# A change to a kernel

A Trainium2 kernel in raw Bass. Each change is traced through the code before it is run; then its result is given, and at the end why.

## The inputs

From the reference program:

~~~python
kernel_name = 'mk_metaformer_d1_conv_nhwc256_r4_55d271'
~~~

The reference program's inputs, by name, type and shape:

~~~text
x: float32 [1, 16, 128, 64]
L0_conv_ln_g: float32 [64]
L0_conv_ln_b: float32 [64]
L0_conv_Wq: float32 [64, 128]
L0_conv_Wkv: float32 [64, 256]
L0_conv_Wg: float32 [64, 128]
L0_conv_bg: float32 [128]
L0_conv_Wo: float32 [128, 64]
L0_conv_bo: float32 [64]
L0_ffn_Wr: float32 [64, 8]
L0_ffn_br: float32 [8]
L0_ffn_W1: float32 [8, 64, 128]
L0_ffn_b1: float32 [8, 128]
L0_ffn_W2: float32 [8, 128, 64]
L0_ffn_b2: float32 [8, 64]
L0_ffn_gamma: float32 [64]
L0_ffn_beta: float32 [64]
~~~

## The kernel

This version passes the check below. Parts that the changes do not touch are left out, as marked.

~~~python
from contextlib import ExitStack
import concourse.bass as bass
from concourse import mybir
F32 = mybir.dt.float32
F16 = mybir.dt.float16
U32 = mybir.dt.uint32
ALU = mybir.AluOpType
ACT = mybir.ActivationFunctionType
AX = mybir.AxisListType.X
ROWS, TOK, DIM = 16, 128, 64
HEADS, HD = 8, 16
INNER = HEADS * HD
EXPERTS, HID = 8, 128
TOKENS = ROWS * TOK
CHUNK = 4
CHUNKS = ROWS // CHUNK
EPS_OUTER, EPS_LN = 1e-6, 1e-5
CAPACITY = float(-(-TOKENS * 5 // (4 * EXPERTS)))
WSCALE = 64.0
SLOT, STACK = HD, 4 * HD
SHIFT = 3 * HD
QK = HEADS * STACK
K_AT = QK + SLOT
VCOLS = 32
STEPS = ROWS + 8
GATED_LATE = 4
GROUPS = ((0, 2), (2, 4), (4, 8), (8, 12), (12, 16))
GROUP_LOAD = (0, 0, 1, 2, 2)
LOADS = ((0, 4), (4, 8), (8, 16))
CHUNK_LOAD = (0, 1, 2, 2)
MOMENTS_AT, CENTER_AT, SCALE_AT = (0, 0, 0, 0, 1), (0, 0, 0, 1, 2), (0, 0, 1, 2, 3)
SPLIT_AT, TRANSPOSE_AT = (0, 0, 2, 3, 4), (0, 1, 3, 4, 5)
V_LNG, V_LNB, V_BG, V_BO, V_GAMMA, V_BETA, V_ALL = 0, 64, 128, 256, 320, 384, 448
W1_HIGH_AT, W1_LOW_AT = 2, 3
WARM_START, WARM_NORM, WARM_ROUTING = 6, 1, 5
def group_of(s):
    return next(g for g, (first, end) in enumerate(GROUPS) if first <= s < end)
def metaformer_kernel(nc, x, w, vectors, columns, w1, w2, b2, out):
    x_d = x.rearrange("p (s d) -> p s d", d=DIM)
    out_d = out.rearrange("p (s d) -> p s d", d=DIM)
    ctx = ExitStack()
    with ctx:
        def sb(name, shape, dt=F32):
            return ctx.enter_context(nc.sbuf_tensor(name, shape, dt))
        def sem(name):
            return ctx.enter_context(nc.semaphore(name))
# ... lines 47 to 61 left out
        gamma_b = vectors_b[:, V_GAMMA:V_GAMMA + DIM]
        beta_b = vectors_b[:, V_BETA:V_BETA + DIM]
        ident = sb("ident", [128, 128])
# ... lines 65 to 99 left out
        t_beta = sb("t_beta", [TOK, ROWS, DIM])
# ... lines 101 to 110 left out
        shares_b = sb("shares_b", [128, 2])
        b2_pick = sb("b2_pick", [TOK, 2, DIM])
        b2_part = sb("b2_part", [TOK, 2, DIM])
        b2_sel = sb("b2_sel", [TOK, DIM])
        w1_sel = sb("w1_sel", [2 * DIM, 2, 2, HID], F16)
        w2_sel = sb("w2_sel", [HID, 2, DIM])
        b1_sel = sb("b1_sel", [HID, 2])
        hid = sb("hid", [HID, 2, TOKENS])
        tn_b2 = sb("tn_b2", [TOK, ROWS, DIM])
        z = sb("z", [TOK, ROWS, DIM])
        stats3 = sb("stats3", [TOK, ROWS, 6])
        mv3 = sb("mv3", [TOK, ROWS, 2])
        rstd3 = sb("rstd3", [TOK, ROWS])
        zc = sb("zc", [TOK, ROWS, DIM])
        zn = sb("zn", [TOK, ROWS, DIM])
        zg = sb("zg", [TOK, ROWS, DIM])
        res = sb("res", [TOK, ROWS, DIM])
        bank = [ctx.enter_context(nc.psum_tensor(f"bank{i}", [128, 512], F32)) for i in range(8)]
        B_PROJ, B_TQK, B_S1, B_S2, B_U, B_UT = 0, 1, 2, 4, 6, 7
# ... lines 130 to 135 left out
        u_p = bank[B_U][:, 0:2 * TOK].rearrange("c (a q) -> c a q", a=2)
        ut_p = bank[B_UT][:, 0:2 * TOK].rearrange("q (h c) -> q h c", h=HEADS)
        y_p = bank[B_U][:, 2 * TOK:2 * TOK + DIM]
        x_tp_p = bank[B_U][:, 0:256].bitcast(F16).rearrange("c (s t) -> c s t", s=CHUNK)
        tn_tp_p = [bank[B_S1 + c][:, 0:256].bitcast(F16).rearrange("c (s t) -> c s t", s=CHUNK)
                   for c in range(CHUNKS)]
        mean_p = bank[B_TQK][0:DIM, 0:1]
        logits_p = bank[B_PROJ][0:1, 0:EXPERTS]
        shares_p = bank[7][:, 0:2]
        z_p = [bank[c][:, 0:CHUNK * DIM].rearrange("t (s d) -> t s d", s=CHUNK) for c in range(CHUNKS)]
        ld = {n: sem(f"loaded_{n}") for n in ("x0", "x1", "x2", "w", "vectors", "columns", "w1", "w2", "b2")}
        pool_order = sem("pool_order")
        dve_order = sem("dve_order")
        consts = sem("consts")
        ident_ok = sem("ident_ok")
        buffers_ok = sem("buffers_ok")
        w_hi_ok, w_lo_ok = sem("w_hi_ok"), sem("w_lo_ok")
        w1_hi_ok, w1_split_ok = sem("w1_hi_ok"), sem("w1_split_ok")
        mv_ok, rstd_ok, scaled_ok, xn_ok = sem("mv_ok"), sem("rstd_ok"), sem("scaled_ok"), sem("xn_ok")
# ... lines 155 to 166 left out
        exp_done = [sem("exp_even_done"), sem("exp_odd_done")]
        pv_done, u_copied, ut_done, ut_read = sem("pv_done"), sem("u_copied"), sem("ut_done"), sem("ut_read")
        og_ok, ogt_done, ogt_copied = sem("og_ok"), sem("ogt_done"), sem("ogt_copied")
        wo_done, t_ok = sem("wo_done"), sem("t_ok")
        mean_done, mean_ok, logits_done = sem("mean_done"), sem("mean_ok"), sem("logits_done")
        r_max, r_exp, top_i_ok = sem("r_max"), sem("r_exp"), sem("top_i_ok")
        shares_ok, shares_done, shares_b_ok = sem("shares_ok"), sem("shares_done"), sem("shares_b_ok")
        w1_sel_ok, b1_sel_ok, w2_sel_ok = sem("w1_sel_ok"), sem("b1_sel_ok"), sem("w2_sel_ok")
        fc1_done, gelu_done, fc2_done = sem("fc1_done"), sem("gelu_done"), sem("fc2_done")
        tn_b2_ok, t_beta_ok = sem("tn_b2_ok"), sem("t_beta_ok")
        z_ok, mv3_ok, rstd3_ok, zg_ok, zn_ok = sem("z_ok"), sem("mv3_ok"), sem("rstd3_ok"), sem("zg_ok"), sem("zn_ok")
        zg_pool_ok = sem("zg_pool_ok")
        stats3_ok, zc_ok = sem("stats3_ok"), sem("zc_ok")
        res_ok = [sem(f"res{c}_ok") for c in range(CHUNKS)]
        stored = sem("stored")
        block = ctx.enter_context(nc.Block())
        WIDE = [TOK, CHUNK, DIM]
        def live(s):
            return 0 <= s < ROWS
        def stack_slots(b, q_slot, k_slot):
            first = q_slot * SLOT
            apart = K_AT + (k_slot - q_slot) * SLOT
            v = stack[:, b, first:first + 2 * apart].rearrange("t (a c) -> t a c", a=2)
            return v[:, :, 0:QK].rearrange("t a (h c) -> t a h c", c=STACK)[:, :, :, 0:SLOT]
        def pair(b, which, p):
            first = which * K_AT + 2 * STACK * p
            return stack[:, b, first:first + 2 * STACK]
        @block.sync
        def _(sp):
            def load_x(n):
                r = slice(*LOADS[n])
                sp.dma_start(x_all[:, r, :], x_d[:, r, :]).then_inc(ld[f"x{n}"], 16)
            load_x(0)
            sp.dma_start(w_in[:, :], w).then_inc(ld["w"], 16)
            load_x(1)
            load_x(2)
            sp.dma_start(columns_in[:, :], columns).then_inc(ld["columns"], 16)
            sp.dma_start(w1_in[:, :, :], w1.rearrange("d (e f) -> d e f", e=EXPERTS)).then_inc(ld["w1"], 16)
            sp.dma_start(w2_in[:, :, :], w2.rearrange("f (e d) -> f e d", e=EXPERTS)).then_inc(ld["w2"], 16)
            sp.dma_start(b2_b[:, :, :], b2.unsqueeze(0).broadcast_to([TOK, EXPERTS, DIM])).then_inc(ld["b2"], 16)
            for c in range(CHUNKS - 1):
                r = slice(c * CHUNK, (c + 1) * CHUNK)
                sp.wait_ge(res_ok[c], 1)
                sp.dma_start(out_d[:, r, :], res[:, r, :]).then_inc(stored, 16)
            sp.wait_ge(stored, 16 * CHUNKS)
        @block.scalar
        def _(act):
            act.dma_start(vectors_b[:, :], vectors.broadcast_to([TOK, V_ALL])).then_inc(ld["vectors"], 16)
            act.wait_ge(consts, 2)
            nc.scalar.activation(table_warm[:, :], neg_half[:, 0:1], ACT.Exp)
            def high_x(c):
                r = slice(*GROUPS[c])
                act.wait_ge(xn_ok, c + 1)
                nc.scalar.activation(x_split[:, r, 0, :], xn[:, r, :], ACT.Copy).then_inc(x_hi_ok, 1)
            def copy_x_t(c):
                act.wait_ge(x_tp, c + 1)
                first, end = GROUPS[c]
                nc.scalar.activation(x_t[:, first:end, :], x_tp_p[:, 0:end - first, :], ACT.Copy).then_inc(x_t_ok, 1)
            def projections(s):
                b = s % 4
                act.wait_ge(proj_done, s + 1)
                if s >= 4:
                    act.wait_ge(split_ok, s - 3)
                    act.wait_ge(gate_ok, s - 3)
                    act.wait_ge(tq2_done, s - 3)
                qk = proj_p[:, 0:2 * INNER].rearrange("t (a h c) -> t a h c", a=2, h=HEADS)
                nc.scalar.activation(stack_slots(b, 0, 0), qk, ACT.Copy, scale=1 / WSCALE)
# ... lines 234 to 236 left out
                if s >= 4:
                    act.wait_ge(pv_done, s - 3)
                nc.scalar.activation(v_aug[:, b, :, 0:HD],
                                     proj_p[:, 3 * INNER:4 * INNER].rearrange("t (h c) -> t h c", h=HEADS),
                                     ACT.Copy, scale=1 / WSCALE).then_inc(proj_copied, 1)
            def gates(s):
                b = s % 4
                act.wait_ge(gate_ok, s + 1)
                if s >= 4:
                    act.wait_ge(ut_read, s - 3)
                nc.scalar.activation(th[:, b, :], gate[:, b, :], ACT.Tanh, scale=0.5).then_inc(tanh_done, 1)
            def probabilities(s, a):
                act.wait_ge(s2_done[a], s + 1)
                if s >= 2:
                    act.wait_ge(pv_done, s - 1)
                nc.scalar.activation(prob[:, s % 2, a], s2_p[a], ACT.Exp, scale=HD ** -0.5).then_inc(exp_done[a], 1)
            def outputs(s):
                b = s % 2
                act.wait_ge(pv_done, s + 1)
                if s >= 2:
                    act.wait_ge(ut_done, s - 1)
                nc.scalar.activation(u_sb[:, b], u_p, ACT.Copy).then_inc(u_copied, 1)
            def gated(s):
                b = s % 2
                act.wait_ge(ogt_done, s + 1)
                if s >= 2:
                    act.wait_ge(wo_done, s - 1)
                nc.scalar.activation(og_t[:, b, :], ogt_p, ACT.Copy).then_inc(ogt_copied, 1)
            def high_w1(e):
                act.wait_ge(ld["w1"], 16)
                nc.scalar.activation(w1_split[:, 0, e:e + 2], w1_in[:, e:e + 2, :], ACT.Copy, scale=WSCALE).then_inc(w1_hi_ok, 1)
            def high_t(c):
                r = slice(c * CHUNK, (c + 1) * CHUNK)
                act.wait_ge(tn_ok, c + 1)
                nc.scalar.activation(tn_split[:, r, 0, :], tn[:, r, :], ACT.Copy).then_inc(tn_hi_ok, 1)
            def copy_tn_t(c):
                act.wait_ge(tn_tp, c + 1)
                nc.scalar.activation(tn_t[:, c * CHUNK:(c + 1) * CHUNK, :], tn_tp_p[c], ACT.Copy).then_inc(tn_t_ok, 1)
            act.wait_ge(ld["w"], 16)
            nc.scalar.activation(w_hi[:, :], w_in[:, :], ACT.Copy, scale=WSCALE).then_inc(w_hi_ok, 1)
            high_x(0)
            copy_x_t(0)
# ... lines 279 to 306 left out
            def exponentials(n, src, width):
                act.wait_ge(r_max, n + 1)
                nc.scalar.activation(soft[0:1, n, 0:width], src, ACT.Exp, bias=soft_max[0:1, n:n + 1],
                                     accum_out=soft_sum[0:1, n:n + 1]).then_inc(r_exp, 1)
            high_t(3)
            exponentials(0, logits_p, EXPERTS)
            copy_tn_t(2)
            exponentials(1, capped[0:1, :], EXPERTS)
            copy_tn_t(3)
            exponentials(2, top_v[0:1, 0:2], 2)
            nc.scalar.activation(table_warm[:, :], neg_half[:, 0:1], ACT.Gelu)
            act.wait_ge(b1_sel_ok, 2)
            for c in range(CHUNKS):
                for j in range(2):
                    n = 2 * c + j
                    act.wait_ge(fc1_done, n + 1)
                    nc.scalar.activation(hid[:, j, c * 512:(c + 1) * 512], bank[n][:, :], ACT.Gelu,
                                         bias=b1_sel[:, j:j + 1], scale=1 / WSCALE).then_inc(gelu_done, 1)
            for c in range(CHUNKS - 1):
                if c < 2:
                    act.wait_ge(zg_pool_ok, c + 1)
                else:
                    act.wait_ge(zg_ok, 1)
                act.wait_ge(rstd3_ok, c + 1)
                for s in range(c * CHUNK, (c + 1) * CHUNK):
                    last = nc.scalar.activation(zn[:, s, :], zg[:, s, :], ACT.Copy, scale=rstd3[:, s:s + 1])
                last.then_inc(zn_ok, 1)
            r = slice((CHUNKS - 1) * CHUNK, ROWS)
            act.wait_ge(res_ok[CHUNKS - 1], 1)
            act.dma_start(out_d[:, r, :], res[:, r, :]).then_inc(stored, 16)
        @block.vector
        def _(dve):
            order = [0]
            def then_next(instruction):
                order[0] += 1
                instruction.then_inc(dve_order, 1)
                dve.wait_ge(dve_order, order[0])
            nc.vector.memset(ones[:, :], 1.0).then_inc(consts, 1)
            nc.vector.memset(neg_half[:, :], -0.5).then_inc(consts, 1)
            def wide(c):
                first, end = GROUPS[c]
                return slice(first, end), [TOK, end - first, DIM]
            def moments(c):
                rows = range(*GROUPS[c])
                dve.wait_ge(ld[f"x{GROUP_LOAD[c]}"], 16)
                for s in rows:
                    last = nc.vector.bn_stats(stats[:, s, :], x_all[:, s, :])
                then_next(last)
                for s in rows:
                    last = nc.vector.bn_aggr(mv[:, s, :], stats[:, s, :])
                last.then_inc(mv_ok, 1)
            def center_x(c):
                r, shape = wide(c)
                dve.wait_ge(mv_ok, c + 1)
                then_next(nc.vector.tensor_tensor(xn[:, r, :], x_all[:, r, :], mv[:, r, 0:1].broadcast_to(shape), ALU.subtract))
                dve.wait_ge(ld["vectors"], 16)
                nc.vector.tensor_tensor(xn[:, r, :], xn[:, r, :], lng_b.unsqueeze(1).broadcast_to(shape),
                                        ALU.mult).then_inc(scaled_ok, 1)
            def scale_x(c):
                r, shape = wide(c)
                dve.wait_ge(scaled_ok, c + 1)
                dve.wait_ge(rstd_ok, c + 1)
                then_next(nc.vector.tensor_tensor(xn[:, r, :], xn[:, r, :], rstd[:, r].unsqueeze(2).broadcast_to(shape), ALU.mult))
                nc.vector.tensor_tensor(xn[:, r, :], xn[:, r, :], lnb_b.unsqueeze(1).broadcast_to(shape),
                                        ALU.add).then_inc(xn_ok, 1)
            def low_x(c):
                r, _ = wide(c)
                dve.wait_ge(x_hi_ok, c + 1)
                nc.vector.tensor_tensor(x_split[:, r, 1, :], xn[:, r, :], x_split[:, r, 0, :], ALU.subtract).then_inc(x_split_ok, 1)
            def copy_stacks(s):
                b = s % 2
                dve.wait_ge(tqk_done, s + 1)
                if s >= 2:
                    for a in range(2):
                        dve.wait_ge(s2_done[a], s - 1)
                nc.vector.tensor_copy(qk_t[:, b], tqk_p).then_inc(tqk_copied, 1)
            def maxima(s):
                b = s % 4
                for a in range(2):
                    dve.wait_ge(s1_done[a], s + 1)
                    q = stack[:, b, 0:QK].rearrange("t (p a c) -> t p a c", p=4, a=2)
                    nc.vector.tensor_reduce(q[:, :, a, SHIFT], s1_p[a], AX, ALU.max, negate=True).then_inc(max_done[a], 1)
            def copy_q(s):
                b = s % 2
                dve.wait_ge(tq2_done, s + 1)
                if s >= 2:
                    for a in range(2):
                        dve.wait_ge(s2_done[a], s - 1)
                nc.vector.tensor_copy(q2_t[:, b], tq2_p).then_inc(tq2_copied, 1)
            def gate_outputs(s):
                b = s % 4
                dve.wait_ge(ut_done, s + 1)
                dve.wait_ge(tanh_done, s + 1)
                if s >= 4:
                    dve.wait_ge(og_ok, s - 3)
                nc.vector.reciprocal(rden[:, b, :], ut_p[:, :, HD])
                nc.vector.scalar_tensor_tensor(out=og1[:, b, :].rearrange("t (h c) -> t h c", h=HEADS),
                                               in0=th[:, b, :].rearrange("t (h c) -> t h c", h=HEADS), scalar=1.0,
                                               in1=ut_p[:, :, 0:HD], op0=ALU.add, op1=ALU.mult).then_inc(ut_read, 1)
            def residual(s):
                dve.wait_ge(wo_done, s + 1)
                dve.wait_ge(x_bo_ok, s // CHUNK + 1)
                nc.vector.tensor_tensor(t_all[:, s, :], y_p, x_bo[:, s, :], ALU.add).then_inc(t_ok, 1)
            def row_stats(s):
                dve.wait_ge(t_ok, s + 1)
                nc.vector.bn_stats(stats2[:, s, :], t_all[:, s, :]).then_inc(stats2_ok, 1)
            def row_moments(s):
                dve.wait_ge(stats2_ok, s + 1)
                nc.vector.bn_aggr(mv2[:, s, :], stats2[:, s, :]).then_inc(mv2_ok, 1)
            def norm_t(c):
                r = slice(c * CHUNK, (c + 1) * CHUNK)
                dve.wait_ge(mv2_ok, (c + 1) * CHUNK)
                nc.vector.tensor_tensor(tc[:, r, :], t_all[:, r, :], mv2[:, r, 0:1].broadcast_to(WIDE),
                                        ALU.subtract).then_inc(tc_ok, 1)
                dve.wait_ge(tc_ok, c + 1)
                dve.wait_ge(rstd2_ok, c + 1)
                nc.vector.tensor_tensor(tn[:, r, :], tc[:, r, :], rstd2[:, r].unsqueeze(2).broadcast_to(WIDE),
                                        ALU.mult).then_inc(tn_ok, 1)
            def low_w1(e):
                dve.wait_ge(w1_hi_ok, e // 2 + 1)
                nc.vector.scalar_tensor_tensor(out=w1_split[:, 1, e:e + 2], in0=w1_in[:, e:e + 2, :], scalar=WSCALE,
                                               in1=w1_split[:, 0, e:e + 2], op0=ALU.mult,
                                               op1=ALU.subtract).then_inc(w1_split_ok, 1)
            moments(0)
            center_x(0)
# ... lines 432 to 436 left out
            nc.vector.scalar_tensor_tensor(out=w_lo[:, :], in0=w_in[:, :], scalar=WSCALE, in1=w_hi[:, :],
                                           op0=ALU.mult, op1=ALU.subtract).then_inc(w_lo_ok, 1)
            scale_x(1)
            for t in range(STEPS):
# ... lines 441 to 471 left out
            dve.wait_ge(mean_done, 1)
            nc.vector.tensor_scalar(mean_col[:, :], mean_p, 1.0 / TOKENS, None, ALU.mult).then_inc(mean_ok, 1)
            dve.wait_ge(logits_done, 1)
            nc.vector.tensor_reduce(soft_max[0:1, 0:1], logits_p, AX, ALU.max, negate=True).then_inc(r_max, 1)
# ... lines 476 to 483 left out
            then_next(nc.vector.max(top_v[0:1, :], weights[0:1, :]))
            nc.vector.tensor_scalar(soft_max[0:1, 2:3], top_v[0:1, 0:1], -1.0, None, ALU.mult).then_inc(r_max, 1)
            nc.vector.max_index(top_i[0:1, :], top_v[0:1, :], weights[0:1, :]).then_inc(top_i_ok, 1)
            dve.wait_ge(top_i_ok, 1)
# ... lines 488 to 493 left out
            then_next(nc.vector.reciprocal(soft_inv[0:1, 2:3], soft_sum[0:1, 2:3]))
            nc.vector.tensor_scalar(shares[0:1, :], soft[0:1, 2, 0:2], soft_inv[0:1, 2:3], None, ALU.mult).then_inc(shares_ok, 1)
            dve.wait_ge(shares_done, 1)
            nc.vector.tensor_copy(shares_b[:, :], shares_p).then_inc(shares_b_ok, 1)
            dve.wait_ge(shares_b_ok, 1)
            dve.wait_ge(ld["w2"], 16)
            for j in range(2):
                nc.vector.tensor_scalar(w2_sel[:, j, :], w2_in[:, bass.ds(expert[j], 1), :].rearrange("f e d -> f (e d)"),
                                        shares_b[:, j:j + 1], None, ALU.mult).then_inc(w2_sel_ok, 1)
            def add_z(c):
                r = slice(c * CHUNK, (c + 1) * CHUNK)
                dve.wait_ge(fc2_done, c + 1)
                dve.wait_ge(tn_b2_ok, c + 1)
                nc.vector.tensor_tensor(z[:, r, :], z_p[c], tn_b2[:, r, :], ALU.add).then_inc(z_ok, 1)
            def stats_z(c):
                dve.wait_ge(z_ok, c + 1)
                for s in range(c * CHUNK, (c + 1) * CHUNK):
                    last = nc.vector.bn_stats(stats3[:, s, :], z[:, s, :])
                last.then_inc(stats3_ok, 1)
            def moments_z(c):
                dve.wait_ge(stats3_ok, c + 1)
                for s in range(c * CHUNK, (c + 1) * CHUNK):
                    last = nc.vector.bn_aggr(mv3[:, s, :], stats3[:, s, :])
                last.then_inc(mv3_ok, 1)
            def center_z(c):
                r = slice(c * CHUNK, (c + 1) * CHUNK)
                dve.wait_ge(mv3_ok, c + 1)
                nc.vector.tensor_tensor(zc[:, r, :], z[:, r, :], mv3[:, r, 0:1].broadcast_to(WIDE), ALU.subtract).then_inc(zc_ok, 1)
            def weight_z(c):
                r = slice(c * CHUNK, (c + 1) * CHUNK)
                dve.wait_ge(zc_ok, c + 1)
                dve.wait_ge(ld["vectors"], 16)
                nc.vector.tensor_tensor(zg[:, r, :], zc[:, r, :], gamma_b.unsqueeze(1).broadcast_to(WIDE),
                                        ALU.mult).then_inc(zg_ok, 1)
            for c in range(CHUNKS):
                add_z(c)
                stats_z(c)
                if c == 3:
                    weight_z(2)
                moments_z(c)
                center_z(c)
            weight_z(CHUNKS - 1)
            c = CHUNKS - 2
            r = slice(c * CHUNK, (c + 1) * CHUNK)
            dve.wait_ge(t_beta_ok, CHUNKS)
            dve.wait_ge(zn_ok, CHUNKS - 1)
            nc.vector.tensor_tensor(res[:, r, :], zn[:, r, :], t_beta[:, r, :], ALU.add).then_inc(res_ok[c], 1)
            c = CHUNKS - 1
            dve.wait_ge(rstd3_ok, c + 1)
            dve.wait_ge(zg_ok, 2)
            for s in range(c * CHUNK, ROWS):
                last = nc.vector.scalar_tensor_tensor(out=res[:, s, :], in0=zg[:, s, :], scalar=rstd3[:, s:s + 1],
                                                      in1=t_beta[:, s, :], op0=ALU.mult, op1=ALU.add)
            last.then_inc(res_ok[c], 1)
        @block.gpsimd
        def _(pool):
            order = [0]
            def then_next(instruction):
                order[0] += 1
                instruction.then_inc(pool_order, 1)
                pool.wait_ge(pool_order, order[0])
            def power(c, mv_, rstd_, scale, eps, rstd_sem):
                r = slice(*c)
                then_next(nc.gpsimd.tensor_scalar(rstd_[:, r], mv_[:, r, 1], scale, eps, ALU.mult, ALU.add))
                nc.gpsimd.tensor_tensor(rstd_[:, r], rstd_[:, r], neg_half[:, r], ALU.pow).then_inc(rstd_sem, 1)
            def power_x(c):
                pool.wait_ge(mv_ok, c + 1)
                power(GROUPS[c], mv, rstd, 1.0 + EPS_LN, EPS_LN * EPS_OUTER, rstd_ok)
            def add_bo(c):
                r = slice(c * CHUNK, (c + 1) * CHUNK)
                pool.wait_ge(ld[f"x{CHUNK_LOAD[c]}"], 16)
                pool.wait_ge(ld["vectors"], 16)
                nc.gpsimd.tensor_tensor(x_bo[:, r, :], x_all[:, r, :], bo_b.unsqueeze(1).broadcast_to(WIDE),
                                        ALU.add).then_inc(x_bo_ok, 1)
            def power_t(c):
                pool.wait_ge(mv2_ok, (c + 1) * CHUNK)
                power((c * CHUNK, (c + 1) * CHUNK), mv2, rstd2, 1.0, EPS_LN, rstd2_ok)
            def center_t(c):
                r = slice(c * CHUNK, (c + 1) * CHUNK)
                pool.wait_ge(mv2_ok, (c + 1) * CHUNK)
                nc.gpsimd.tensor_tensor(tc[:, r, :], t_all[:, r, :], mv2[:, r, 0:1].broadcast_to(WIDE),
                                        ALU.subtract).then_inc(tc_ok, 1)
            def scale_t(c):
                r = slice(c * CHUNK, (c + 1) * CHUNK)
                pool.wait_ge(tc_ok, c + 1)
                pool.wait_ge(rstd2_ok, c + 1)
                nc.gpsimd.tensor_tensor(tn[:, r, :], tc[:, r, :], rstd2[:, r].unsqueeze(2).broadcast_to(WIDE),
                                        ALU.mult).then_inc(tn_ok, 1)
            def low_t(c):
                r = slice(c * CHUNK, (c + 1) * CHUNK)
                pool.wait_ge(tn_ok, c + 1)
                pool.wait_ge(tn_hi_ok, c + 1)
                nc.gpsimd.tensor_tensor(tn_split[:, r, 1, :], tn[:, r, :], tn_split[:, r, 0, :], ALU.subtract).then_inc(tn_split_ok, 1)
            def add_beta(c):
                r = slice(c * CHUNK, (c + 1) * CHUNK)
                pool.wait_ge(ld["vectors"], 16)
                pool.wait_ge(t_ok, (c + 1) * CHUNK)
                nc.gpsimd.tensor_tensor(t_beta[:, r, :], t_all[:, r, :], beta_b.unsqueeze(1).broadcast_to(WIDE),
                                        ALU.add).then_inc(t_beta_ok, 1)
            def gate_input(s):
                b = s % 4
                pool.wait_ge(qkg_ok, s + 1)
                if s >= 4:
                    pool.wait_ge(tanh_done, s - 3)
                nc.gpsimd.tensor_tensor(gate[:, b, :], qkg[:, b, 2 * INNER:3 * INNER], bg_b, ALU.add).then_inc(gate_ok, 1)
            def low(s):
                b = s % 4
                pool.wait_ge(qkg_ok, s + 1)
                nc.gpsimd.tensor_tensor(stack_slots(b, 2, 1),
                                        qkg[:, b, 0:2 * INNER].rearrange("t (a h c) -> t a h c", a=2, h=HEADS),
                                        stack_slots(b, 0, 0), ALU.subtract).then_inc(split_ok, 1)
            def divide(s):
                b = s % 4
                pool.wait_ge(ut_read, s + 1)
                if s >= 4:
                    pool.wait_ge(ogt_done, s - 3)
                nc.gpsimd.tensor_tensor(og[:, b, :].rearrange("t (h c) -> t h c", h=HEADS),
                                        og1[:, b, :].rearrange("t (h c) -> t h c", h=HEADS),
                                        rden[:, b, :].unsqueeze(2).broadcast_to([TOK, HEADS, HD]),
                                        ALU.mult).then_inc(og_ok, 1)
            pool.wait_ge(consts, 2)
            nc.gpsimd.affine_select(out=ident[:, :], in_=ones[:, :], compare_op=ALU.is_equal, fill=0.0, base=0,
                                    pattern=[[-1, 128]], channel_multiplier=1).then_inc(ident_ok, 1)
            pool.wait_ge(ident_ok, 1)
            nc.gpsimd.tensor_copy(ident16[:, :], ident[:, :]).then_inc(ident_ok, 1)
            for first in (0, K_AT):
                v = stack[:, :, first:first + QK].rearrange("t b (h c) -> t b h c", c=STACK)
# ... lines 621 to 628 left out
            power_x(2)
            pool.wait_ge(ld["vectors"], 16)
            for t in range(STEPS):
                if t in (1, 2):
# ... lines 633 to 656 left out
            expert = [pool.value_load(top_i[0:1, j:j + 1], min_val=0, max_val=EXPERTS - 1) for j in range(2)]
            pool.wait_ge(ld["columns"], 16)
            for j in range(2):
                nc.gpsimd.tensor_copy(b1_sel[:, j:j + 1], b1_t[:, bass.ds(expert[j], 1)]).then_inc(b1_sel_ok, 1)
            pool.wait_ge(ld["b2"], 16)
            for j in range(2):
                last = nc.gpsimd.tensor_copy(b2_pick[:, j, :], b2_b[:, bass.ds(expert[j], 1), :].rearrange("t e d -> t (e d)"))
            then_next(last)
            pool.wait_ge(shares_b_ok, 1)
            for j in range(2):
                last = nc.gpsimd.tensor_scalar(b2_part[:, j, :], b2_pick[:, j, :], shares_b[:, j:j + 1], None, ALU.mult)
            then_next(last)
            then_next(nc.gpsimd.tensor_tensor(b2_sel[:, :], b2_part[:, 0, :], b2_part[:, 1, :], ALU.add))
            for c in range(CHUNKS):
                r = slice(c * CHUNK, (c + 1) * CHUNK)
                nc.gpsimd.tensor_tensor(tn_b2[:, r, :], tn[:, r, :], b2_sel[:, :].unsqueeze(1).broadcast_to(WIDE),
                                        ALU.add).then_inc(tn_b2_ok, 1)
            for c in range(CHUNKS):
                pool.wait_ge(mv3_ok, c + 1)
                power((c * CHUNK, (c + 1) * CHUNK), mv3, rstd3, 1.0, EPS_LN, rstd3_ok)
                if c < 2:
                    r = slice(c * CHUNK, (c + 1) * CHUNK)
                    pool.wait_ge(zc_ok, c + 1)
                    pool.wait_ge(ld["vectors"], 16)
                    nc.gpsimd.tensor_tensor(zg[:, r, :], zc[:, r, :], gamma_b.unsqueeze(1).broadcast_to(WIDE),
                                            ALU.mult).then_inc(zg_pool_ok, 1)
                if 0 < c < CHUNKS - 1:
                    r = slice((c - 1) * CHUNK, c * CHUNK)
                    pool.wait_ge(zn_ok, c)
                    nc.gpsimd.tensor_tensor(res[:, r, :], zn[:, r, :], t_beta[:, r, :], ALU.add).then_inc(res_ok[c - 1], 1)
        @block.tensor
        def _(pe):
            def transpose_x(c):
                pe.wait_ge(x_split_ok, c + 1)
                if c > 0:
                    pe.wait_ge(x_t_ok, c)
                if TRANSPOSE_AT[c] > 3:
                    pe.wait_ge(u_copied, TRANSPOSE_AT[c] - 3)
                if TRANSPOSE_AT[c] > 5:
                    pe.wait_ge(t_ok, TRANSPOSE_AT[c] - 5)
                first, end = GROUPS[c]
                for i in range(end - first):
                    last = nc.tensor.transpose(x_tp_p[:, i, :], x_split[:, first + i].rearrange("t l d -> t (l d)"),
                                               ident16[:, :])
                last.then_inc(x_tp, 1)
            def project(s):
                pe.wait_ge(x_t_ok, group_of(s) + 1)
                if s > 0:
                    pe.wait_ge(proj_copied, s)
                if s > GATED_LATE:
                    pe.wait_ge(ogt_copied, s - GATED_LATE)
                if s == 0:
                    pe.wait_ge(w_hi_ok, 1)
                nc.tensor.matmul(proj_p, x_t[:, s, :], w_hi[:, :], start=True, stop=False)
                if s == 0:
                    pe.wait_ge(w_lo_ok, 1)
                nc.tensor.matmul(proj_p, x_t[:, s, :], w_lo[:, :], start=False, stop=True).then_inc(proj_done, 1)
            def transpose_stacks(s):
                b = s % 4
                pe.wait_ge(split_ok, s + 1)
                pe.wait_ge(proj_copied, s + 1)
                if s > 0:
                    pe.wait_ge(tqk_copied, s)
                for which in range(2):
                    for p in range(4):
                        last = nc.tensor.transpose(tqk_p[:, which, p, :], pair(b, which, p), ident16[:, :])
                last.then_inc(tqk_done, 1)
            def scores(s, a):
                b, r = s % 2, slice(64 * a, 64 * a + SHIFT)
                pe.wait_ge(tqk_copied, s + 1)
                if s > 0:
                    pe.wait_ge(max_done[a], s)
                for p in range(4):
                    last = nc.tensor.matmul(s1_p[a][:, p, :], qk_t[r, b, 0, p, :], qk_t[r, b, 1, p, :],
                                            start=True, stop=True)
                last.then_inc(s1_done[a], 1)
            def transpose_q(s):
                b = s % 4
                for a in range(2):
                    pe.wait_ge(max_done[a], s + 1)
                if s > 0:
                    pe.wait_ge(tq2_copied, s)
                if s > 1:
                    pe.wait_ge(ut_read, s - 1)
                for p in range(4):
                    last = nc.tensor.transpose(tq2_p[:, p, :], pair(b, 0, p), ident16[:, :])
                last.then_inc(tq2_done, 1)
            def shifted_scores(s, a):
                b, r = s % 2, slice(64 * a, 64 * a + STACK)
                pe.wait_ge(tq2_copied, s + 1)
                if s > 0:
                    pe.wait_ge(exp_done[a], s)
                for p in range(4):
                    last = nc.tensor.matmul(s2_p[a][:, p, :], qk_t[r, b, 1, p, :], q2_t[r, b, p, :],
                                            start=True, stop=True)
                last.then_inc(s2_done[a], 1)
# ... lines 753 to 767 left out
            def transpose_outputs(s):
                pe.wait_ge(u_copied, s + 1)
                pe.wait_ge(tq2_copied, min(s + 2, ROWS))
                if s == ROWS - 1:
                    pe.wait_ge(ut_read, s)
                for a in range(2):
                    last = nc.tensor.transpose(ut_p.rearrange("q (p a) c -> q p a c", a=2)[:, :, a, :],
                                               u_sb[:, s % 2, a, :], ident[:, :])
                last.then_inc(ut_done, 1)
            def transpose_gated(s):
                pe.wait_ge(og_ok, s + 1)
                pe.wait_ge(proj_copied, min(s + GATED_LATE + 1, ROWS))
                if s > 0:
                    pe.wait_ge(ogt_copied, s)
                nc.tensor.transpose(ogt_p, og[:, s % 4, :], ident[:, :]).then_inc(ogt_done, 1)
            def project_out(s):
                if s == 0:
                    pe.wait_ge(ld["columns"], 16)
                pe.wait_ge(ogt_copied, s + 1)
                pe.wait_ge(u_copied, min(s + 3, ROWS))
                if s > 0:
                    pe.wait_ge(t_ok, s)
                nc.tensor.matmul(y_p, og_t[:, s % 2, :], wo, start=True, stop=True).then_inc(wo_done, 1)
            def sum_tokens(c):
                pe.wait_ge(tc_ok, c + 1)
                pe.wait_ge(rstd2_ok, c + 1)
                if c == 0:
                    pe.wait_ge(tqk_copied, ROWS)
                for s in range(c * CHUNK, (c + 1) * CHUNK):
                    last = nc.tensor.matmul(mean_p, tc[:, s, :], rstd2[:, s:s + 1], start=s == 0, stop=s == ROWS - 1)
                if c == CHUNKS - 1:
                    last.then_inc(mean_done, 1)
            def transpose_tn(c):
                pe.wait_ge(tn_split_ok, c + 1)
                if c < 2:
                    pe.wait_ge(max_done[c], ROWS)
                else:
                    pe.wait_ge(exp_done[c - 2], ROWS)
                for i in range(CHUNK):
                    last = nc.tensor.transpose(tn_tp_p[c][:, i, :],
                                               tn_split[:, c * CHUNK + i].rearrange("t l d -> t (l d)"), ident16[:, :])
                last.then_inc(tn_tp, 1)
            def stay_warm(target, columns, count):
                with pe.Fori(0, count):
                    for _ in range(4):
                        nc.tensor.matmul(target, ident16[:, :], columns, start=True, stop=True)
# ... lines 814 to 816 left out
            def between_last_rows():
                pe.wait_ge(tqk_copied, ROWS)
                stay_warm(bank[B_TQK][:, 0:256], ones[:, :].bitcast(F16), 1)
            for t in range(STEPS):
# ... lines 821 to 849 left out
                if live(t - 5):
                    project_out(t - 5)
            pe.wait_ge(ld["columns"], 16)
            nc.tensor.matmul(logits_p, ones[0:1, 0:1], br_row, start=True, stop=False)
            for c in range(CHUNKS):
# ... lines 855 to 858 left out
            pe.wait_ge(mean_ok, 1)
            nc.tensor.matmul(logits_p, mean_col[:, :], wr, start=False, stop=True).then_inc(logits_done, 1)
            transpose_tn(2)
            transpose_tn(3)
            stay_warm(bank[B_U][:, 0:256], ones[:, :].bitcast(F16), WARM_ROUTING)
            def fc1(c):
                pe.wait_ge(tn_t_ok, c + 1)
                for j in range(2):
                    n = 2 * c + j
                    if c == 0:
                        pe.wait_ge(w1_sel_ok, j + 1)
                    if n in (2, 4):
                        pe.wait_ge(tn_t_ok, n // 2 + 2)
                    if n == 7:
                        pe.wait_ge(shares_b_ok, 1)
                    for part in range(2):
                        last = nc.tensor.matmul(bank[n][:, :], w1_sel[:, j, part, :],
                                                tn_t[:, c * CHUNK:(c + 1) * CHUNK, :].rearrange("c s t -> c (s t)"),
                                                start=part == 0, stop=part == 1)
                    last.then_inc(fc1_done, 1)
            def fc2(c):
                pe.wait_ge(gelu_done, 2 * c + 2)
                pe.wait_ge(w2_sel_ok, 2)
                for i in range(CHUNK):
                    s = c * CHUNK + i
                    for j in range(2):
                        last = nc.tensor.matmul(z_p[c][:, i, :], hid[:, j, s * TOK:(s + 1) * TOK], w2_sel[:, j, :],
                                                start=j == 0, stop=j == 1)
                last.then_inc(fc2_done, 1)
            fc1(0)
            pe.wait_ge(shares_ok, 1)
            nc.tensor.matmul(shares_p, ones[0:1, :], shares[0:1, :], start=True, stop=True).then_inc(shares_done, 1)
            fc1(1)
            for c in range(CHUNKS):
                fc2(c)
                if c + 2 < CHUNKS:
                    fc1(c + 2)
def kernel(**inputs):
    import numpy as _np
    import concourse.bacc as _bacc
    from concourse import mybir as _mybir
    from concourse.bass_utils import run_bass_kernel_spmd as _run
    a = {name: _np.asarray(value) for name, value in inputs.items()}
    wkv = a["L0_conv_Wkv"]
    columns = _np.zeros((128, DIM + 3 * EXPERTS), _np.float32)
    columns[:, 0:DIM] = a["L0_conv_Wo"]
    columns[:, DIM:DIM + EXPERTS] = a["L0_ffn_b1"].T
    columns[0:DIM, DIM + EXPERTS:DIM + 2 * EXPERTS] = a["L0_ffn_Wr"]
    columns[0, DIM + 2 * EXPERTS:] = a["L0_ffn_br"]
    laid_out = {
        "x": a["x"][0].transpose(1, 0, 2).reshape(TOK, ROWS * DIM),
        "w": _np.tile(_np.concatenate([a["L0_conv_Wq"], wkv[:, :INNER], a["L0_conv_Wg"], wkv[:, INNER:]], 1), (2, 1)),
        "vectors": _np.concatenate([a["L0_conv_ln_g"], a["L0_conv_ln_b"], a["L0_conv_bg"], a["L0_conv_bo"],
                                    a["L0_ffn_gamma"], a["L0_ffn_beta"]])[None],
        "columns": columns,
        "w1": _np.tile(a["L0_ffn_W1"].transpose(1, 0, 2).reshape(DIM, EXPERTS * HID), (2, 1)),
        "w2": a["L0_ffn_W2"].transpose(1, 0, 2).reshape(HID, EXPERTS * DIM),
        "b2": a["L0_ffn_b2"],
    }
    nc = _bacc.Bacc("TRN2", target_bir_lowering=False, num_devices=1)
    arrays, args = {}, []
    for name, value in laid_out.items():
        value = _np.ascontiguousarray(value)
        arrays[f"in_{name}"] = value
        args.append(nc.dram_tensor(f"in_{name}", value.shape, _mybir.dt.from_np(value.dtype), kind="ExternalInput").ap())
    args.append(nc.dram_tensor("out_0", (TOK, ROWS * DIM), _mybir.dt.float32, kind="ExternalOutput").ap())
    metaformer_kernel(nc, *args)
    got = _run(nc, [arrays], core_ids=[0]).results[0]["out_0"]
    return _np.ascontiguousarray(_np.asarray(got).reshape(TOK, ROWS, DIM).transpose(1, 0, 2))[None]
~~~

## The check

Each version is built for the chip and then run in the instruction-level simulator with its race detector on. The run must end, and the outputs must be finite and agree with the reference within bounds. A version can fail by a data race, a semaphore race, a deadlock, NaN or inf, wrong values, a read of memory that it has not written, or a refusal by the build. The simulator fills memory that was never written with NaN and refuses most reads of bytes that still belong to an earlier tile. The race detector takes semaphore waits and drains, with what follows from them, as order. Queue order serves between TensorE's matmuls and transposes, except in the row-tile case below; on another engine it does not order a compute instruction's write after an earlier compute instruction's read, whatever the distance. It also counts as data races, when nothing orders them, two engines on one PSUM bank and 32-partition quadrant, reads included; two matmuls from different row tiles of one tiling mode into one bank and quadrant; and two Pool instructions in which different Q7 cores both read or both write the same 16 partitions, the cores being counted from each operand's start partition. A wait on an engine's compute instruction covers its earlier compute instructions. Most reads of SBUF or PSUM bytes last written under another tensor's name are refused, padding included.

## Change 1, to the kernel above

~~~diff
--- before.py
+++ after.py
@@ -117,6 +117,7 @@
         b1_sel = sb("b1_sel", [HID, 2])
         hid = sb("hid", [HID, 2, TOKENS])
         tn_b2 = sb("tn_b2", [TOK, ROWS, DIM])
+        z_t = sb("z_t", [2 * DIM, 2, 2, TOK])
         z = sb("z", [TOK, ROWS, DIM])
         stats3 = sb("stats3", [TOK, ROWS, 6])
         mv3 = sb("mv3", [TOK, ROWS, 2])
@@ -142,7 +143,9 @@
         mean_p = bank[B_TQK][0:DIM, 0:1]
         logits_p = bank[B_PROJ][0:1, 0:EXPERTS]
         shares_p = bank[7][:, 0:2]
-        z_p = [bank[c][:, 0:CHUNK * DIM].rearrange("t (s d) -> t s d", s=CHUNK) for c in range(CHUNKS)]
+        z_tp = [bank[b][:, 0:2 * TOK].rearrange("d (i t) -> d i t", i=2) for b in (0, 2, 0, 2)]
+        z_p = [[bank[b][:, 0:CHUNK * DIM].rearrange("t (s d) -> t s d", s=CHUNK) for b in pair]
+               for pair in ((1, 1), (3, 3), (1, 1), (4, 5))]
         ld = {n: sem(f"loaded_{n}") for n in ("x0", "x1", "x2", "w", "vectors", "columns", "w1", "w2", "b2")}
         pool_order = sem("pool_order")
         dve_order = sem("dve_order")
@@ -173,11 +176,12 @@
         shares_ok, shares_done, shares_b_ok = sem("shares_ok"), sem("shares_done"), sem("shares_b_ok")
         w1_sel_ok, b1_sel_ok, w2_sel_ok = sem("w1_sel_ok"), sem("b1_sel_ok"), sem("w2_sel_ok")
         fc1_done, gelu_done, fc2_done = sem("fc1_done"), sem("gelu_done"), sem("fc2_done")
+        z_t_ok, z_back = sem("z_t_ok"), sem("z_back")
         tn_b2_ok, t_beta_ok = sem("tn_b2_ok"), sem("t_beta_ok")
         z_ok, mv3_ok, rstd3_ok, zg_ok, zn_ok = sem("z_ok"), sem("mv3_ok"), sem("rstd3_ok"), sem("zg_ok"), sem("zn_ok")
         zg_pool_ok = sem("zg_pool_ok")
         stats3_ok, zc_ok = sem("stats3_ok"), sem("zc_ok")
-        res_ok = [sem(f"res{c}_ok") for c in range(CHUNKS)]
+        res_ok = [sem(f"res{c}_ok") for c in range(CHUNKS + 1)]
         stored = sem("stored")
         block = ctx.enter_context(nc.Block())
         WIDE = [TOK, CHUNK, DIM]
@@ -208,7 +212,10 @@
                 r = slice(c * CHUNK, (c + 1) * CHUNK)
                 sp.wait_ge(res_ok[c], 1)
                 sp.dma_start(out_d[:, r, :], res[:, r, :]).then_inc(stored, 16)
-            sp.wait_ge(stored, 16 * CHUNKS)
+            r = slice(ROWS - 4, ROWS - 2)
+            sp.wait_ge(res_ok[CHUNKS - 1], 1)
+            sp.dma_start(out_d[:, r, :], res[:, r, :]).then_inc(stored, 16)
+            sp.wait_ge(stored, 16 * (CHUNKS + 1))
         @block.scalar
         def _(act):
             act.dma_start(vectors_b[:, :], vectors.broadcast_to([TOK, V_ALL])).then_inc(ld["vectors"], 16)
@@ -315,14 +322,22 @@
             copy_tn_t(3)
             exponentials(2, top_v[0:1, 0:2], 2)
             nc.scalar.activation(table_warm[:, :], neg_half[:, 0:1], ACT.Gelu)
-            act.wait_ge(b1_sel_ok, 2)
-            for c in range(CHUNKS):
+            def gelus(c):
                 for j in range(2):
                     n = 2 * c + j
                     act.wait_ge(fc1_done, n + 1)
                     nc.scalar.activation(hid[:, j, c * 512:(c + 1) * 512], bank[n][:, :], ACT.Gelu,
                                          bias=b1_sel[:, j:j + 1], scale=1 / WSCALE).then_inc(gelu_done, 1)
-            for c in range(CHUNKS - 1):
+            def copy_z_t(c):
+                act.wait_ge(fc2_done, c + 1)
+                if c >= 2:
+                    act.wait_ge(z_back, 2 * (c - 1))
+                if c < CHUNKS - 1:
+                    nc.scalar.activation(z_t[:, c % 2], z_tp[c], ACT.Copy).then_inc(z_t_ok, 1)
+                else:
+                    nc.scalar.activation(z_t[:, c % 2, 0], z_tp[c][:, 0, :], ACT.Copy).then_inc(z_t_ok, 1)
+                    nc.scalar.activation(z_t[:, c % 2, 1], z_tp[c][:, 1, :], ACT.Copy).then_inc(z_t_ok, 1)
+            def scale_z(c):
                 if c < 2:
                     act.wait_ge(zg_pool_ok, c + 1)
                 else:
@@ -331,8 +346,20 @@
                 for s in range(c * CHUNK, (c + 1) * CHUNK):
                     last = nc.scalar.activation(zn[:, s, :], zg[:, s, :], ACT.Copy, scale=rstd3[:, s:s + 1])
                 last.then_inc(zn_ok, 1)
-            r = slice((CHUNKS - 1) * CHUNK, ROWS)
-            act.wait_ge(res_ok[CHUNKS - 1], 1)
+            act.wait_ge(b1_sel_ok, 2)
+            gelus(0)
+            gelus(1)
+            copy_z_t(0)
+            gelus(2)
+            copy_z_t(1)
+            gelus(3)
+            copy_z_t(2)
+            copy_z_t(3)
+            scale_z(0)
+            scale_z(1)
+            scale_z(2)
+            r = slice(ROWS - 2, ROWS)
+            act.wait_ge(res_ok[CHUNKS], 1)
             act.dma_start(out_d[:, r, :], res[:, r, :]).then_inc(stored, 16)
         @block.vector
         def _(dve):
@@ -500,51 +527,56 @@
             for j in range(2):
                 nc.vector.tensor_scalar(w2_sel[:, j, :], w2_in[:, bass.ds(expert[j], 1), :].rearrange("f e d -> f (e d)"),
                                         shares_b[:, j:j + 1], None, ALU.mult).then_inc(w2_sel_ok, 1)
-            def add_z(c):
-                r = slice(c * CHUNK, (c + 1) * CHUNK)
-                dve.wait_ge(fc2_done, c + 1)
+            def add_z(first, end, back, added):
+                r = slice(first, end)
+                c = first // CHUNK
+                dve.wait_ge(z_back, back)
                 dve.wait_ge(tn_b2_ok, c + 1)
-                nc.vector.tensor_tensor(z[:, r, :], z_p[c], tn_b2[:, r, :], ALU.add).then_inc(z_ok, 1)
-            def stats_z(c):
-                dve.wait_ge(z_ok, c + 1)
-                for s in range(c * CHUNK, (c + 1) * CHUNK):
+                nc.vector.tensor_tensor(z[:, r, :], z_p[c][first % CHUNK // 2][:, first % CHUNK:first % CHUNK + end - first, :],
+                                        tn_b2[:, r, :], ALU.add).then_inc(z_ok, 1)
+                dve.wait_ge(z_ok, added)
+                for s in range(first, end):
                     last = nc.vector.bn_stats(stats3[:, s, :], z[:, s, :])
                 last.then_inc(stats3_ok, 1)
-            def moments_z(c):
-                dve.wait_ge(stats3_ok, c + 1)
-                for s in range(c * CHUNK, (c + 1) * CHUNK):
+            def moments_z(first, end, added):
+                dve.wait_ge(stats3_ok, added)
+                for s in range(first, end):
                     last = nc.vector.bn_aggr(mv3[:, s, :], stats3[:, s, :])
                 last.then_inc(mv3_ok, 1)
             def center_z(c):
                 r = slice(c * CHUNK, (c + 1) * CHUNK)
                 dve.wait_ge(mv3_ok, c + 1)
                 nc.vector.tensor_tensor(zc[:, r, :], z[:, r, :], mv3[:, r, 0:1].broadcast_to(WIDE), ALU.subtract).then_inc(zc_ok, 1)
-            def weight_z(c):
-                r = slice(c * CHUNK, (c + 1) * CHUNK)
-                dve.wait_ge(zc_ok, c + 1)
+            def weight_z(first, end, added):
+                dve.wait_ge(mv3_ok, added)
                 dve.wait_ge(ld["vectors"], 16)
-                nc.vector.tensor_tensor(zg[:, r, :], zc[:, r, :], gamma_b.unsqueeze(1).broadcast_to(WIDE),
-                                        ALU.mult).then_inc(zg_ok, 1)
-            for c in range(CHUNKS):
-                add_z(c)
-                stats_z(c)
-                if c == 3:
-                    weight_z(2)
-                moments_z(c)
+                for s in range(first, end):
+                    last = nc.vector.scalar_tensor_tensor(out=zg[:, s, :], in0=z[:, s, :], scalar=mv3[:, s, 0:1], in1=gamma_b,
+                                                          op0=ALU.subtract, op1=ALU.mult)
+                last.then_inc(zg_ok, 1)
+            def finish_z(first, end, powers, weighted, done):
+                dve.wait_ge(zg_ok, weighted)
+                dve.wait_ge(rstd3_ok, powers)
+                dve.wait_ge(t_beta_ok, CHUNKS)
+                for s in range(first, end):
+                    last = nc.vector.scalar_tensor_tensor(out=res[:, s, :], in0=zg[:, s, :], scalar=rstd3[:, s:s + 1],
+                                                          in1=t_beta[:, s, :], op0=ALU.mult, op1=ALU.add)
+                last.then_inc(done, 1)
+            for c in range(2):
+                add_z(c * CHUNK, (c + 1) * CHUNK, 2 * c + 2, c + 1)
+                moments_z(c * CHUNK, (c + 1) * CHUNK, c + 1)
                 center_z(c)
-            weight_z(CHUNKS - 1)
-            c = CHUNKS - 2
-            r = slice(c * CHUNK, (c + 1) * CHUNK)
-            dve.wait_ge(t_beta_ok, CHUNKS)
-            dve.wait_ge(zn_ok, CHUNKS - 1)
-            nc.vector.tensor_tensor(res[:, r, :], zn[:, r, :], t_beta[:, r, :], ALU.add).then_inc(res_ok[c], 1)
-            c = CHUNKS - 1
-            dve.wait_ge(rstd3_ok, c + 1)
-            dve.wait_ge(zg_ok, 2)
-            for s in range(c * CHUNK, ROWS):
-                last = nc.vector.scalar_tensor_tensor(out=res[:, s, :], in0=zg[:, s, :], scalar=rstd3[:, s:s + 1],
-                                                      in1=t_beta[:, s, :], op0=ALU.mult, op1=ALU.add)
-            last.then_inc(res_ok[c], 1)
+            add_z(8, 12, 6, 3)
+            moments_z(8, 12, 3)
+            weight_z(8, 12, 3)
+            add_z(12, 14, 7, 4)
+            moments_z(12, 14, 4)
+            add_z(14, 16, 8, 5)
+            moments_z(14, 16, 5)
+            weight_z(12, 14, 4)
+            weight_z(14, 16, 5)
+            finish_z(12, 14, 4, 2, res_ok[CHUNKS - 1])
+            finish_z(14, 16, 5, 3, res_ok[CHUNKS])
         @block.gpsimd
         def _(pool):
             order = [0]
@@ -671,19 +703,27 @@
                 r = slice(c * CHUNK, (c + 1) * CHUNK)
                 nc.gpsimd.tensor_tensor(tn_b2[:, r, :], tn[:, r, :], b2_sel[:, :].unsqueeze(1).broadcast_to(WIDE),
                                         ALU.add).then_inc(tn_b2_ok, 1)
-            for c in range(CHUNKS):
+            def finish_res(c):
+                r = slice(c * CHUNK, (c + 1) * CHUNK)
+                pool.wait_ge(zn_ok, c + 1)
+                nc.gpsimd.tensor_tensor(res[:, r, :], zn[:, r, :], t_beta[:, r, :], ALU.add).then_inc(res_ok[c], 1)
+            for c in range(2):
+                r = slice(c * CHUNK, (c + 1) * CHUNK)
                 pool.wait_ge(mv3_ok, c + 1)
                 power((c * CHUNK, (c + 1) * CHUNK), mv3, rstd3, 1.0, EPS_LN, rstd3_ok)
-                if c < 2:
-                    r = slice(c * CHUNK, (c + 1) * CHUNK)
-                    pool.wait_ge(zc_ok, c + 1)
-                    pool.wait_ge(ld["vectors"], 16)
-                    nc.gpsimd.tensor_tensor(zg[:, r, :], zc[:, r, :], gamma_b.unsqueeze(1).broadcast_to(WIDE),
-                                            ALU.mult).then_inc(zg_pool_ok, 1)
-                if 0 < c < CHUNKS - 1:
-                    r = slice((c - 1) * CHUNK, c * CHUNK)
-                    pool.wait_ge(zn_ok, c)
-                    nc.gpsimd.tensor_tensor(res[:, r, :], zn[:, r, :], t_beta[:, r, :], ALU.add).then_inc(res_ok[c - 1], 1)
+                pool.wait_ge(zc_ok, c + 1)
+                pool.wait_ge(ld["vectors"], 16)
+                nc.gpsimd.tensor_tensor(zg[:, r, :], zc[:, r, :], gamma_b.unsqueeze(1).broadcast_to(WIDE),
+                                        ALU.mult).then_inc(zg_pool_ok, 1)
+            pool.wait_ge(mv3_ok, 3)
+            power((8, 12), mv3, rstd3, 1.0, EPS_LN, rstd3_ok)
+            pool.wait_ge(mv3_ok, 4)
+            power((12, 14), mv3, rstd3, 1.0, EPS_LN, rstd3_ok)
+            pool.wait_ge(mv3_ok, 5)
+            power((14, 16), mv3, rstd3, 1.0, EPS_LN, rstd3_ok)
+            finish_res(0)
+            finish_res(1)
+            finish_res(2)
         @block.tensor
         def _(pe):
             def transpose_x(c):
@@ -877,22 +917,37 @@
                                                 start=part == 0, stop=part == 1)
                     last.then_inc(fc1_done, 1)
             def fc2(c):
-                pe.wait_ge(gelu_done, 2 * c + 2)
                 pe.wait_ge(w2_sel_ok, 2)
-                for i in range(CHUNK):
-                    s = c * CHUNK + i
-                    for j in range(2):
-                        last = nc.tensor.matmul(z_p[c][:, i, :], hid[:, j, s * TOK:(s + 1) * TOK], w2_sel[:, j, :],
+                if c >= 2:
+                    pe.wait_ge(z_t_ok, c - 1)
+                for j in range(2):
+                    pe.wait_ge(gelu_done, 2 * c + j + 1)
+                    for h in range(2):
+                        rows = hid[:, j, c * CHUNK * TOK:(c + 1) * CHUNK * TOK].rearrange("f (i h t) -> f h i t", i=2, h=2)
+                        last = nc.tensor.matmul(z_tp[c][DIM * h:DIM * (h + 1)], w2_sel[:, j, :], rows[:, h],
                                                 start=j == 0, stop=j == 1)
                 last.then_inc(fc2_done, 1)
+            def transpose_z(c):
+                if c == 2:
+                    pe.wait_ge(z_ok, 1)
+                for i in range(2):
+                    pe.wait_ge(z_t_ok, c + 1 if c < CHUNKS - 1 else c + i + 1)
+                    nc.tensor.transpose(z_p[c][i][:, 2 * i:2 * i + 2, :].rearrange("t s d -> t (s d)"), z_t[:, c % 2, i, :],
+                                        ident[:, :]).then_inc(z_back, 1)
             fc1(0)
             pe.wait_ge(shares_ok, 1)
             nc.tensor.matmul(shares_p, ones[0:1, :], shares[0:1, :], start=True, stop=True).then_inc(shares_done, 1)
             fc1(1)
-            for c in range(CHUNKS):
-                fc2(c)
-                if c + 2 < CHUNKS:
-                    fc1(c + 2)
+            fc2(0)
+            fc1(2)
+            transpose_z(0)
+            fc2(1)
+            fc1(3)
+            transpose_z(1)
+            fc2(2)
+            fc2(3)
+            transpose_z(2)
+            transpose_z(3)
 def kernel(**inputs):
     import numpy as _np
     import concourse.bacc as _bacc
~~~

### Trace

1. The diff by hunk.
- New SBUF tensor `z_t` [128, 2, 2, 128] F32, 2 KiB per partition.
- `z_tp` on banks 0, 2, 0, 2; `z_p` becomes pairs of views on banks 1, 3, 1, (4, 5).
- Semaphores `z_t_ok` and `z_back`; `res_ok` grows to five.
- SP: also stores rows 12–13 after `res_ok[3]`; final wait is 16 * 5.
- ACT: `gelus` and `copy_z_t` interleaved, then `scale_z`; stores rows 14–15 after `res_ok[4]`.
- DVE: `add_z`, `moments_z`, `weight_z`, `finish_z` by row range; chunk 3 is split in two; `center_z` runs only for chunks 0 and 1.
- Pool: five `power` calls; `finish_res` for chunks 0–2 at the end.
- PE: `fc2` now produces a transposed result; `transpose_z` turns it back; new issue order.

2. Is the layout right? `w2_sel[:, j, :]` is stationary [128, 64] and `rows[:, h]` is moving [128, 2, 128], so the result is [64, 2, 128], matching `z_tp[c][DIM * h:DIM * (h + 1)]`. The split `"f (i h t) -> f h i t"` makes local row 2i + h. Hence partition 64h + d, slot i, column t holds z of row 2i + h. The transpose of `z_t[:, c % 2, i, :]` gives [t, 64h + d], written to slots 2i and 2i + 1 of `z_p`, flattened to 128 columns. Row 2i + h lands in slot 2i + h. All operands are F32, `ident` included. The mapping closes.

3. Do the accumulation groups disturb each other? The issue order is j0h0, j0h1, j1h0, j1h1, with `start=j == 0`. The h = 0 output lies on partitions 0–63 and h = 1 on 64–127. The Trainium skill's PSUM page says `first_mm` clears a bank only over the quadrants that the matmul writes, so h1's start leaves quadrants 0 and 1 alone. Both matmuls use all 128 rows, so these are column tiles, not different row tiles. An output starting at partition 64 with 64 columns is a legal column position. The sums hold.

4. PE on banks 0 and 2. `fc2(0)` writes bank 0 after `gelu_done` 1, which ends the Gelu read of bank 0. ACT may still read bank 1, a different bank. `fc2(1)` writes bank 2 after `gelu_done` 3, which is the n = 2 read. `fc2(2)` reuses bank 0 after `z_t_ok` ≥ 1, the end of `copy_z_t(0)`; `fc2(3)` reuses bank 2 after `z_t_ok` ≥ 2. ACT's `copy_z_t(2)` on bank 0 may overlap `fc2(3)` on bank 2. No pair shares a bank unordered.

5. Banks 1, 3, 4, 5. `transpose_z(0)` writes bank 1 after `fc2(0)` waited for `gelu_done` 2. `transpose_z(1)` writes bank 3 after `gelu_done` 4. `transpose_z(2)` rewrites bank 1: could DVE still be reading chunk 0? `pe.wait_ge(z_ok, 1)` is met only by the first `add_z`. `transpose_z(3)` writes banks 4 and 5, whose Gelu reads ended by `gelu_done` 8, awaited in `fc2(3)`. The fc1 result in each of banks 1, 3, 4 and 5 is therefore read before its bank is overwritten.

6. Does DVE read a bank while PE still writes it? `z_back` rises twice per chunk: 2, 4, 6, then 7 and 8. `add_z(0..4)` waits 2, the next 4, the next 6. `add_z(12, 14, 7, 4)` reads bank 4 while the other half goes to bank 5. Index `first % CHUNK // 2` gives 0 for 12 and 1 for 14; the slots are 0:2 and 2:4, exactly those written. That closes the split.

7. `z_t` reuse. `copy_z_t(2)` overwrites half 0 after `z_back` ≥ 2, both transposes of chunk 0. `copy_z_t(3)` waits 4, both transposes of chunk 1. For reads, `transpose_z` waits `z_t_ok` 1, 2, 3, and for chunk 3 4 then 5, matching the two separate copies. Every byte of the slot is written under that name before its read.

8. Can ACT and PE block each other? ACT: Gelu 0–3, copy 0, Gelu 4–5, copy 1, Gelu 6–7, copies 2 and 3. PE: fc1(0), shares, fc1(1), fc2(0), fc1(2), transpose 0, fc2(1), fc1(3), transpose 1, fc2(2), fc2(3), transposes 2 and 3. Copy 0 needs only fc2(0), which needs Gelu 0–1. Gelu 4–5 need fc1(2), issued before transpose 0. Copy 1 needs fc2(1), behind transpose 0, which needs copy 0. Gelu 6–7 need fc1(3), issued before transpose 1. Copy 2 needs fc2(2) and transpose 0. Transpose 2 needs the first `add_z`, which needs `tn_b2_ok` and transpose 0. No cycle appears.

9. Did fc1 lose an order by moving? It keeps `tn_t_ok` for banks 2 to 5, through `if n in (2, 4)`, and `shares_b_ok` before bank 7. Nothing of the new fc2 sits on banks 4 to 7 before Gelu has read them. `hid` is read per j after `gelu_done` 2c + j + 1. The waits hold.

10. DVE counts. `z_ok` and `stats3_ok` go 1 to 5, with `added` 1, 2, 3, 4, 5. `mv3_ok` matches. `weight_z` raises `zg_ok` to 1, 2, 3. Rows 8–11 take 1, consumed by `scale_z(2)`; `finish_z` waits 2 and 3. All increments come from one engine in the order awaited. `weight_z` computes (z − mean) * gamma with a [128, 1] scalar, the same value as before, and its z and mv3 reads follow `mv3_ok`. `zc` for chunks 2 and 3 has no reader left. Values agree.

11. Pool. `rstd3_ok` rises to 5; `scale_z(c)` waits c + 1 and `finish_z` waits 4 and 5. The Pool product for chunks 0 and 1 waits `zc_ok` 1 and 2, both produced. `finish_res(2)` now reads `t_beta` on Pool: is its write ordered? `add_beta`'s calls are in left-out lines, but they must precede the printed tail, and each `then_next` there waits on a later Pool instruction, which covers the earlier writes. Pool's wait for `mv3_ok` 5 before `finish_res(0)` cannot block, since before its fifth `mv3_ok` increment DVE waits for nothing that Pool issues after this wait.

12. Outputs. SP stores chunks 0, 1, 2 and rows 12–13, ACT stores rows 14–15: five increments of 16, matching `16 * (CHUNKS + 1)`. The slices are disjoint and each store waits its own `res_ok`. `pair` and `b` in the new comprehension are local to it, so the later `def pair` is unaffected.

13. Weighing. Every new bank reuse, buffer reuse and count closes on a printed wait. The riskiest new access is `transpose_z(2)` into bank 1, which DVE has just read for chunk 0; `pe.wait_ge(z_ok, 1)` closes it. The half-bank column outputs at partition 64 come next and are legal by the column-tile rule. The forecast is a pass.

Verdict before the run: it passes the check (chance of passing: 90 in 100).

### Result

The version passed the check. It also gave the right result on a Trainium2 chip.

## Why change 1 passed

A near version failed with a data race:

~~~text
PsumBankConflict: PSUM bank conflict (core 0): PE WRITE(bank3) and the earlier Activation READ(bank3) both use PSUM bank 3, partitions 0-31, and nothing orders them: the earlier instruction is Activation instruction #186 and engine PE is only synchronized with Activation instructions through #185.
Prior Instruction I-510 : ACT Activation out=[dt.float32@z_t_set+384:[[512, 128], [1, 128]]] in=[dt.float32@bank3_set+128:[[512, 128], [1, 128]], 0, 1, 0] func=ActivationFunctionType.Copy  update:S[z_t_ok]++1
[cut]
~~~

From that version to this one:

~~~diff
--- before.py
+++ after.py
@@ -144,6 +144,7 @@
         logits_p = bank[B_PROJ][0:1, 0:EXPERTS]
         shares_p = bank[7][:, 0:2]
-        z_tp = [bank[c][:, 0:2 * TOK].rearrange("d (i t) -> d i t", i=2) for c in range(CHUNKS)]
-        z_p = [bank[c][:, 2 * TOK:2 * TOK + CHUNK * DIM].rearrange("t (s d) -> t s d", s=CHUNK) for c in range(CHUNKS)]
+        z_tp = [bank[b][:, 0:2 * TOK].rearrange("d (i t) -> d i t", i=2) for b in (0, 2, 0, 2)]
+        z_p = [[bank[b][:, 0:CHUNK * DIM].rearrange("t (s d) -> t s d", s=CHUNK) for b in pair]
+               for pair in ((1, 1), (3, 3), (1, 1), (4, 5))]
         ld = {n: sem(f"loaded_{n}") for n in ("x0", "x1", "x2", "w", "vectors", "columns", "w1", "w2", "b2")}
         pool_order = sem("pool_order")
@@ -532,5 +533,5 @@
                 dve.wait_ge(z_back, back)
                 dve.wait_ge(tn_b2_ok, c + 1)
-                nc.vector.tensor_tensor(z[:, r, :], z_p[c][:, first % CHUNK:first % CHUNK + end - first, :],
+                nc.vector.tensor_tensor(z[:, r, :], z_p[c][first % CHUNK // 2][:, first % CHUNK:first % CHUNK + end - first, :],
                                         tn_b2[:, r, :], ALU.add).then_inc(z_ok, 1)
                 dve.wait_ge(z_ok, added)
@@ -918,4 +919,6 @@
             def fc2(c):
                 pe.wait_ge(w2_sel_ok, 2)
+                if c >= 2:
+                    pe.wait_ge(z_t_ok, c - 1)
                 for j in range(2):
                     pe.wait_ge(gelu_done, 2 * c + j + 1)
@@ -926,7 +929,9 @@
                 last.then_inc(fc2_done, 1)
             def transpose_z(c):
+                if c == 2:
+                    pe.wait_ge(z_ok, 1)
                 for i in range(2):
                     pe.wait_ge(z_t_ok, c + 1 if c < CHUNKS - 1 else c + i + 1)
-                    nc.tensor.transpose(z_p[c][:, 2 * i:2 * i + 2, :].rearrange("t s d -> t (s d)"), z_t[:, c % 2, i, :],
+                    nc.tensor.transpose(z_p[c][i][:, 2 * i:2 * i + 2, :].rearrange("t s d -> t (s d)"), z_t[:, c % 2, i, :],
                                         ident[:, :]).then_inc(z_back, 1)
             fc1(0)
~~~

The easiest place to break is chunk 3, where `copy_z_t` makes two ACT copies, each raising `z_t_ok`, while `transpose_z(3)` starts its first transpose at `z_t_ok` 4, when only the first copy is known to be complete. The second copy may still be reading. `z_tp` for chunk 3 is bank 2 and `z_p` is banks `(4, 5)`, so PE writes elsewhere.

The near version kept both in bank c, at different columns. Its message shows ACT #186 reading `bank3_set+128` into `z_t_set+384`: half 1 (256) plus slot 1 (128), the second copy. PE was synchronized through #185, likely the first copy, so the PE write is likely the first transpose of chunk 3. The rule, in the check and in the Trainium skill's PSUM page, goes by bank and 32-partition quadrant; separate columns do not help. Chunks 0 to 2 have one copy, awaited whole.

The new bank choice reuses banks: `pe.wait_ge(z_t_ok, c - 1)` covers banks 0 and 2, although `transpose_z(1)`, issued before `fc2(2)`, has already waited for `z_t_ok` 2, and `pe.wait_ge(z_ok, 1)` guards bank 1 against the first `add_z`. No run shows the version without these two waits (not run). Splitting chunk 3 over banks 4 and 5 also separates `add_z(12, 14, 7, 4)`, reading bank 4, from the second transpose.

The trace in hindsight. The forecast was right. Steps 4 and 5 decided it, with step 6 for the DVE reads: they give the banks and waits that keep PE, ACT and DVE apart. The place where the near version broke was not asked about directly: step 7 treats the counts 4 and 5 only as order on `z_t` bytes, not on ACT's second copy still reading PSUM while PE writes. The banks listed in steps 4 and 5, 2 against 4 and 5, do close it. Step 13 ranked the bank 1 reuse first; the near run points to chunk 3 instead. Step 11 rested on the left-out `add_beta` calls; the pass settles for the simulator that `finish_res(2)` reads `t_beta` in order.

To carry over. When a PSUM copy is split so that PE may start after its first part, check that what PE then writes is in another bank than the part still being read; other columns of that bank and quadrant do not suffice.
